# A change to a kernel

A Trainium2 kernel in Tile for eight cores. Each change is traced through the code before it is run; then its result is given, and at the end why.

## The reference

~~~python
import numpy as np
import jax
import jax.numpy as jnp
def _softmax(x, axis=-1):
    return jax.nn.softmax(x, axis=axis)
def _gelu(x):
    return jax.nn.gelu(x, approximate=True)
def _silu(x):
    return jax.nn.silu(x)
def _sigmoid(x):
    return jax.nn.sigmoid(x)
def _layernorm(x, axis=-1, eps=1e-05):
    m = jnp.mean(x, axis=axis, keepdims=True)
    v = jnp.var(x, axis=axis, keepdims=True)
    return (x - m) / jnp.sqrt(v + eps)
def _scatter_add(tgt, idx, src, axis=0):
    return tgt.at[idx].add(src)
def _segment_sum(src, seg, n):
    return jax.ops.segment_sum(src, seg, n)
kernel_name = 'mk_seq_postln_d1_jaxref_r8_3b742f'
def setup_float32(seed: int=0):
    np.random.seed(seed)
    _w = jnp.asarray
    def _L0_attn_setup():
        import jax, jax.numpy as jnp
        import numpy as np
        D_MODEL = 128
        N_HEADS = 16
        D_HEAD = D_MODEL // N_HEADS
        GN_EPS = 1e-05
        key = jax.random.key(0)
        ks = jax.random.split(key, 5)
        B, T = (2, 256)
        s = 1.0 / np.sqrt(D_MODEL)
        x = jax.random.normal(ks[0], (B, T, D_MODEL), dtype=jnp.float32)
        W_q = jax.random.normal(ks[1], (D_MODEL, D_MODEL), dtype=jnp.float32) * s
        W_k = jax.random.normal(ks[2], (D_MODEL, D_MODEL), dtype=jnp.float32) * s
        W_v = jax.random.normal(ks[3], (D_MODEL, D_MODEL), dtype=jnp.float32) * s
        W_o = jax.random.normal(ks[4], (D_MODEL, D_MODEL), dtype=jnp.float32) * s
        gn_weight = jnp.ones((D_MODEL,), dtype=jnp.float32)
        gn_bias = jnp.zeros((D_MODEL,), dtype=jnp.float32)
        return {'x': x, 'W_q': W_q, 'W_k': W_k, 'W_v': W_v, 'W_o': W_o, 'gn_weight': gn_weight, 'gn_bias': gn_bias}
    _L0_attn_in = _L0_attn_setup()
    def _L0_ffn_setup():
        import jax, jax.numpy as jnp
        import numpy as np
        TOP_K = 2
        NUM_EXPERTS = 8
        DIM = 128
        HIDDEN = 352
        BS, SLEN = (2, 128)
        def _grouped_ffn(x, w1, w2, w3, counts):
            num_experts = w1.shape[0]
            ends = jnp.cumsum(counts)
            starts = ends - counts
            t = jnp.arange(x.shape[0])
            out = jnp.zeros((x.shape[0], w2.shape[-1]), x.dtype)
            for e in range(num_experts):
                m = ((t >= starts[e]) & (t < ends[e])).astype(x.dtype)[:, None]
                xe = x * m
                h = jax.nn.silu(xe @ w1[e]) * (xe @ w3[e])
                out = out + h @ w2[e] * m
            return out
        key = jax.random.key(0)
        k = jax.random.split(key, 5)
        std = 0.02
        return {'x': jax.random.normal(k[0], (BS, SLEN, DIM), jnp.float32), 'gate_w': jax.random.normal(k[1], (NUM_EXPERTS, DIM), jnp.float32) * std, 'expert_bias': jnp.zeros((NUM_EXPERTS,), jnp.float32), 'w1': jax.random.normal(k[2], (NUM_EXPERTS, DIM, HIDDEN), jnp.float32) * std, 'w2': jax.random.normal(k[3], (NUM_EXPERTS, HIDDEN, DIM), jnp.float32) * std, 'w3': jax.random.normal(k[4], (NUM_EXPERTS, DIM, HIDDEN), jnp.float32) * std}
    _L0_ffn_in = _L0_ffn_setup()
    _d = {'L0_attn_x': _L0_attn_in['x'], 'L0_attn_W_q': _L0_attn_in['W_q'], 'L0_attn_W_k': _L0_attn_in['W_k'], 'L0_attn_W_v': _L0_attn_in['W_v'], 'L0_attn_W_o': _L0_attn_in['W_o'], 'L0_attn_gn_weight': _L0_attn_in['gn_weight'], 'L0_attn_gn_bias': _L0_attn_in['gn_bias'], 'L0_ffn_gate_w': _L0_ffn_in['gate_w'], 'L0_ffn_expert_bias': _L0_ffn_in['expert_bias'], 'L0_ffn_w1': _L0_ffn_in['w1'], 'L0_ffn_w2': _L0_ffn_in['w2'], 'L0_ffn_w3': _L0_ffn_in['w3']}
    _x0 = _d['L0_attn_x']
    _d['L0_attn_x'] = jax.random.normal(jax.random.fold_in(jax.random.key(0), 1), (2, 1024, 128), dtype=_x0.dtype)
    del _x0
    return _d
def reference_float32(L0_attn_x, L0_attn_W_q, L0_attn_W_k, L0_attn_W_v, L0_attn_W_o, L0_attn_gn_weight, L0_attn_gn_bias, L0_ffn_gate_w, L0_ffn_expert_bias, L0_ffn_w1, L0_ffn_w2, L0_ffn_w3):
    def _L0_attn_ref(x, W_q, W_k, W_v, W_o, gn_weight, gn_bias):
        import jax, jax.numpy as jnp
        import numpy as np
        D_MODEL = 128
        N_HEADS = 16
        D_HEAD = D_MODEL // N_HEADS
        GN_EPS = 1e-05
        B, T, _ = x.shape
        H, Dh = (N_HEADS, D_HEAD)
        q = (x @ W_q.T).reshape(B, T, H, Dh)
        k = (x @ W_k.T).reshape(B, T, H, Dh)
        v = (x @ W_v.T).reshape(B, T, H, Dh)
        gammas = jnp.asarray([1.0 - 2.0 ** (-5.0 - i) for i in range(H)], dtype=jnp.float32)
        idx = jnp.arange(T, dtype=jnp.float32)
        diff = idx[:, None] - idx[None, :]
        decay = jnp.where(diff >= 0, gammas[:, None, None] ** jnp.maximum(diff, 0.0), 0.0)
        scale = jnp.sqrt(jnp.asarray(Dh, dtype=x.dtype))
        qk = jnp.einsum('bthd,bshd->bhts', q, k)
        attn = qk * decay[None] / scale
        y = jnp.einsum('bhts,bshd->bthd', attn, v)
        yg = y.transpose(0, 2, 3, 1)
        mean = yg.mean(axis=(2, 3), keepdims=True)
        var = yg.var(axis=(2, 3), keepdims=True)
        yn = (yg - mean) / jnp.sqrt(var + GN_EPS)
        yn = yn * gn_weight.reshape(1, H, Dh, 1) + gn_bias.reshape(1, H, Dh, 1)
        y = yn.transpose(0, 3, 1, 2).reshape(B, T, H * Dh)
        return y @ W_o.T
    def _L0_ffn_ref(x, gate_w, expert_bias, w1, w2, w3):
        import jax, jax.numpy as jnp
        import numpy as np
        TOP_K = 2
        NUM_EXPERTS = 8
        DIM = 128
        HIDDEN = 352
        BS, SLEN = (2, 128)
        def _grouped_ffn(x, w1, w2, w3, counts):
            num_experts = w1.shape[0]
            ends = jnp.cumsum(counts)
            starts = ends - counts
            t = jnp.arange(x.shape[0])
            out = jnp.zeros((x.shape[0], w2.shape[-1]), x.dtype)
            for e in range(num_experts):
                m = ((t >= starts[e]) & (t < ends[e])).astype(x.dtype)[:, None]
                xe = x * m
                h = jax.nn.silu(xe @ w1[e]) * (xe @ w3[e])
                out = out + h @ w2[e] * m
            return out
        bs, slen, dim = x.shape
        num_experts = gate_w.shape[0]
        xf = x.reshape(bs * slen, dim)
        scores = jax.nn.softmax((xf @ gate_w.T).astype(jnp.float32), axis=-1)
        _, sel = jax.lax.top_k(scores + expert_bias, TOP_K)
        top_scores = jnp.take_along_axis(scores, sel, axis=1).reshape(-1)
        sel_flat = sel.reshape(-1)
        counts = jnp.zeros((num_experts,), jnp.int32).at[sel_flat].add(1)
        order = jnp.argsort(sel_flat, stable=True)
        top_scores_sorted = top_scores[order]
        token_idx = order // TOP_K
        routed = xf[token_idx] * top_scores_sorted[:, None].astype(xf.dtype)
        routed_out = _grouped_ffn(routed, w1, w2, w3, counts)
        out = jnp.zeros_like(xf).at[token_idx].add(routed_out)
        return out.reshape(bs, slen, dim)
    x = L0_attn_x
    x = _layernorm(x + _L0_attn_ref(x, L0_attn_W_q, L0_attn_W_k, L0_attn_W_v, L0_attn_W_o, L0_attn_gn_weight, L0_attn_gn_bias), axis=-1)
    x = _layernorm(x + _L0_ffn_ref(x, L0_ffn_gate_w, L0_ffn_expert_bias, L0_ffn_w1, L0_ffn_w2, L0_ffn_w3), axis=-1)
    return x
_drawn_inputs = setup_float32
def setup_float32(seed=0):
    import zlib
    import numpy as np
    out = dict(_drawn_inputs(seed))
    spreads = {'L0_attn_gn_weight': (1.0, 0.2),
     'L0_attn_gn_bias': (0.0, 0.1),
     'L0_ffn_expert_bias': (0.0, 0.8)}
    factors = {'L0_ffn_gate_w': 8.0, 'L0_ffn_w1': 8.0, 'L0_ffn_w2': 8.0, 'L0_ffn_w3': 8.0}
    for name, (base, spread) in spreads.items():
        noise = np.random.default_rng([zlib.crc32(name.encode()), seed]).standard_normal(out[name].shape)
        drawn = base * np.exp(spread * noise) if base else spread * noise
        out[name] = jnp.asarray(drawn.astype(out[name].dtype))
    for name, factor in factors.items():
        out[name] = (out[name] * factor).astype(out[name].dtype)
    return out
def setup_inputs():
    return {k: jnp.asarray(v).astype(jnp.bfloat16) for k, v in setup_float32(0).items()}
def reference(**inputs):
    out = reference_float32(**{k: v.astype(jnp.float32) for k, v in inputs.items()})
    return jax.tree.map(lambda v: v.astype(jnp.bfloat16), out)
~~~

## The kernel

This version passes the check below.

~~~python
import numpy as np
import ml_dtypes
import concourse.bass as bass
from concourse import mybir
BF = mybir.dt.bfloat16
F32 = mybir.dt.float32
ALU = mybir.AluOpType
ACTF = mybir.ActivationFunctionType
AX = mybir.AxisListType
H, DH, D, E, HID = 16, 8, 128, 8, 352
G8 = [list(range(8))]
def input_shard_spec():
    return {"L0_attn_x": ("core_a", ("core_b", "hbm"), None)}
def _pack(parts):
    cols, off, pos = [], {}, 0
    for name, a in parts:
        b = np.ascontiguousarray(a).view(np.uint16).reshape(128, -1)
        off[name] = (pos, b.shape[1], a.dtype == np.float32)
        pos += b.shape[1]
        cols.append(b)
    return np.ascontiguousarray(np.concatenate(cols, axis=1)).view(np.float32), off
def _consts():
    bf, f4 = ml_dtypes.bfloat16, np.float32
    gam = np.array([1.0 - 2.0 ** (-5.0 - i) for i in range(H)], dtype=np.float64)
    lg = np.log(gam)
    ch = np.arange(D)
    hh = ch // DH
    bm = (hh[:, None] == hh[None, :]).astype(np.float64)
    cm = np.eye(D) - 1.0 / D
    t = np.arange(256)
    dq = np.exp(lg[hh][:, None] * t[None, :])
    qm = ((ch[:, None] % 32) // 8 == np.arange(4)[None, :]).astype(np.float64)
    s = np.arange(128)
    dk = np.exp(-lg[None, None, :] * (s[:, None, None] + 128.0 * np.arange(2)[None, :, None]))
    wt = np.zeros((D, 8, 8))
    for p in range(8):
        for r in range(8):
            if r // 4 == p // 4 and r < p:
                wt[:, p, r] = np.exp(lg[hh] * 256.0 * (p - r))
    ss = np.arange(128) % 64
    cau = (np.arange(64)[None, :] >= ss[:, None]).astype(np.float64)
    t1 = _pack([("dk", dk.reshape(128, 32).astype(f4)), ("qm", qm.astype(f4)), ("dq", dq.astype(bf)), ("bm", bm.astype(bf))])
    t2 = _pack([("wt", wt.reshape(128, 64).astype(f4)), ("gm", (bm / 8192.0).astype(f4)), ("cau", cau.astype(bf)), ("cm", cm.astype(bf))])
    return t1, t2
def bc(ap, axis, n):
    a = ap.unsqueeze(axis)
    sh = list(a.shape)
    sh[axis] = n
    return a.to_broadcast(sh)
def kernel(tc, ins, outs):
    nc = tc.nc
    V, S, P, T, SP = nc.vector, nc.scalar, nc.gpsimd, nc.tensor, nc.sync
    ET = mybir.EngineType
    out = outs[0]
    (t1_np, o1), (t2_np, o2) = _consts()
    t1_d = nc.inline_tensor(t1_np, name="t1_tab")
    t2_d = nc.inline_tensor(t2_np, name="t2_tab")
    x = ins["L0_attn_x"].rearrange("b t c -> (b t) c")
    with tc.sbuf_pool(name="sb", bufs=1) as sb, tc.psum_pool(name="ps", bufs=1) as ps:
        def st(shape, dt, name):
            return sb.tile(shape, dt, name=name)
        def bank(tag, name, shape=(128, 512), dt=F32):
            return ps.tile(list(shape), dt, name=name, tag=tag)
        ug = st([128, 8, 8], F32, "ug")
        stall = st([128, 8, 4], F32, "stall")
        ev = [st([128, 8, 128], BF, f"ev{i}") for i in range(2)]
        with tc.collective(replica_groups=G8, shared_outs=[ug[:], stall[:], ev[0][:], ev[1][:]], sems=4) as cc, \
                tc.manual_schedule(engines={ET.PE, ET.Activation, ET.DVE, ET.SP}):
            sems = cc.sems
            S.preload_act_table_set("natural_log_exp_and_others")
            pidv = V.partition_id()
            xs0 = st([128, 2, 128], BF, "xs0")
            SP.dma_start(out=xs0[:], in_=x.rearrange("(i p) c -> p i c", p=128))
            wr = {k: st([128, 128], BF, "w" + k) for k in "qkvo"}
            t1 = st([128, t1_np.shape[1]], F32, "t1")
            t2 = st([128, t2_np.shape[1]], F32, "t2")
            def tab(tile, off, name):
                p, n, f = off[name]
                a = tile[:, p // 2:(p + n) // 2]
                return a if f else a.bitcast(BF)
            SP.dma_start(out=wr["k"][:], in_=ins["L0_attn_W_k"][:, :])
            SP.dma_start(out=wr["v"][:], in_=ins["L0_attn_W_v"][:, :])
            SP.dma_start(out=t1[:], in_=t1_d[:, :])
            SP.dma_start(out=wr["q"][:], in_=ins["L0_attn_W_q"][:, :])
            SP.dma_start(out=t2[:], in_=t2_d[:, :])
            SP.dma_start(out=wr["o"][:], in_=ins["L0_attn_W_o"][:, :])
            w1 = st([128, 8, HID], BF, "w1")
            w3 = st([128, 8, HID], BF, "w3")
            w2a = st([128, 8, 256], BF, "w2a")
            w2b = st([96, 8, 128], BF, "w2b")
            w1s, w3s, w2 = ins["L0_ffn_w1"].rearrange("e c h -> c e h"), ins["L0_ffn_w3"].rearrange("e c h -> c e h"), ins["L0_ffn_w2"]
            gw = st([8, 128], BF, "gw")
            gn = st([128, 2], BF, "gn")
            eb = st([128, 8], BF, "eb")
            SP.dma_start(out=gw[:], in_=ins["L0_ffn_gate_w"][:, :])
            SP.dma_start(out=gn[:, 0:1], in_=ins["L0_attn_gn_weight"][:].unsqueeze(1))
            SP.dma_start(out=gn[:, 1:2], in_=ins["L0_attn_gn_bias"][:].unsqueeze(1))
            SP.dma_start(out=eb[:], in_=ins["L0_ffn_expert_bias"][:].partition_broadcast(128))
            dk = tab(t1, o1, "dk").rearrange("p (c h) -> p c h", c=2)
            qm, dq, bm = (tab(t1, o1, n) for n in ("qm", "dq", "bm"))
            wtall, gmat, cau, cmat = (tab(t2, o2, n) for n in ("wt", "gm", "cau", "cm"))
            idt = st([128, 128], BF, "idt")
            ident = idt[:]
            P.memset(ident, 1.0)
            P.affine_select(out=ident, in_=ident, compare_op=ALU.is_equal, fill=0.0, base=0, pattern=[[-1, 128]], channel_multiplier=1)
            v4 = st([128, 2, 4, 4, 32], BF, "v4")
            V.memset(v4[:], 0.0)
            epsv = st([128, 2], F32, "epsv")
            V.memset(epsv[:, 0:1], 1e-5 * 1024)
            V.memset(epsv[:, 1:2], 0.0)
            epst = st([128, 1], F32, "epst")
            V.memset(epst[:], 1e-5)
            mh = st([128, 1], F32, "mh")
            V.memset(mh[:], -0.5)
            on = st([128, 128], BF, "on")
            V.memset(on[:], 1.0)
            tpx = bank("b0", "tpx", (128, 2, 128), BF)
            for i in range(2):
                T.transpose(tpx[:, i, :], xs0[:, i, :], ident)
            xT = st([128, 256], BF, "xT")
            V.tensor_copy(xT[:], tpx[:].rearrange("p i c -> p (i c)"))
            wT = {k: st([128, 128], BF, "wT" + k) for k in "kvq"}
            def wtrans(k, tag):
                tpw = bank(tag, "tp" + k, (128, 128), BF)
                T.transpose(tpw[:], wr[k][:], ident)
                return tpw
            tpk = wtrans("k", "b1")
            S.activation(wT["k"][:], tpk[:], ACTF.Copy)
            tpv = wtrans("v", "b2")
            S.activation(wT["v"][:], tpv[:], ACTF.Copy)
            Kp = bank("b1", "Kp", (128, 2, 128))
            Vp = bank("b2", "Vp", (128, 2, 128))
            for dst, k in ((Kp, "k"), (Vp, "v")):
                for i in range(2):
                    T.matmul(dst[:, i, :], xT[:, 128 * i:128 * i + 128], wT[k][:], start=True, stop=True)
            tpq = wtrans("q", "b6")
            kd = st([128, 2, 128], BF, "kd")
            vb = st([128, 2, 128], BF, "vb")
            V.tensor_tensor(kd[:].rearrange("p c (h d) -> p (c h) d", h=H), Kp[:].rearrange("p c (h d) -> p (c h) d", h=H),
                            bc(dk.rearrange("p c h -> p (c h)"), 2, DH), ALU.mult)
            V.tensor_copy(wT["q"][:], tpq[:])
            S.activation(vb[:], Vp[:], ACTF.Copy, scale=float(8.0 ** -0.5))
            for j in range(4):
                P.tensor_copy(v4[:, :, :, j, 8 * j:8 * j + 8], vb[:].rearrange("p c (g r) -> p c g r", g=4)[:, :, :, 8 * j:8 * j + 8])
            tk = bank("b3", "tk", (128, 2, 128), BF)
            for i in range(2):
                T.transpose(tk[:, i, :], kd[:, i, :], ident)
            qp = bank("b5", "qp", (128, 256))
            T.matmul(qp[:], wT["q"][:], xT[:], start=True, stop=True)
            up3 = bank("b7", "up3", (128, 128))
            T.matmul(up3[:], kd[:, 0, :], vb[:, 0, :], start=True, stop=False)
            T.matmul(up3[:], kd[:, 1, :], vb[:, 1, :], start=False, stop=True)
            up = bank("b0", "up", (128, 3, 128))
            T.matmul(up[:, 1, :], kd[:, 0, :], vb[:, 0, :], start=True, stop=True)
            T.matmul(up[:, 2, :], kd[:, 0, :], vb[:, 0, :], start=True, stop=False)
            T.matmul(up[:, 2, :], kd[0:64, 1, :], vb[0:64, 1, :], start=False, stop=True)
            T.matmul(up[:, 0, :], kd[0:64, 0, :], vb[0:64, 0, :], start=True, stop=True)
            gT = st([128, 8], BF, "gT")
            gtp = bank("b6", "gtp", (128, 8), BF)
            T.transpose(gtp[:], gw[:], ident[0:8, 0:8])
            kT = st([128, 256], BF, "kT")
            S.activation(kT[:], tk[:].rearrange("p i c -> p (i c)"), ACTF.Copy)
            qd = st([128, 256], BF, "qd")
            V.tensor_tensor(qd[:], qp[:], dq, ALU.mult)
            qe = st([128, 4, 256], BF, "qe")
            S.activation(qe[:, 3, :], qd[:], ACTF.Copy, scale=qm[:, 3:4])
            for j in (0, 1, 2):
                V.tensor_scalar(qe[:, j, :], qd[:], qm[:, j:j + 1], None, op0=ALU.mult)
            um = st([128, 128], F32, "um")
            V.tensor_tensor(um[:], up3[:], bm, ALU.mult)
            uc = st([128, 8], F32, "uc")
            V.tensor_reduce(uc[:], um[:].rearrange("p (h d) -> p d h", h=H), AX.X, ALU.add)
            n0 = cc.remote_dma_broadcast_einops(ug[:], uc[:], remote_sem=sems[0], repeat="R p f -> S p R f")
            upr = st([128, 3, 128], BF, "upr")
            cs = st([128, 3, 128], BF, "cs")
            S.activation(upr[:], up[:], ACTF.Copy)
            P.tensor_tensor(cs[:], upr[:], bc(bm, 1, 3), ALU.mult)
            S.activation(gT[:], gtp[:], ACTF.Copy)
            pg = [bank(f"b{1 + g}", f"pg{g}", (128, 2, 4, 64)) for g in range(4)]
            pb = [st([128, 2, 4, 64], BF, f"pb{g}") for g in range(4)]
            pr = [st([128, 2, 4, 64], BF, f"pr{g}") for g in range(3)]
            for c in range(2):
                for g in range(4):
                    for hf in range(2):
                        o = 128 * c + 64 * hf
                        T.matmul(pg[g][64 * hf:64 * hf + 64, c], kT[32 * g:32 * g + 32, o:o + 64], qe[32 * g:32 * g + 32, :, o:o + 64],
                                 start=True, stop=True, tile_position=(32 * g, 64 * hf))
            def pmask(g, src, eng=V):
                eng.tensor_tensor(pb[g][:].rearrange("p c j t -> p (c j) t"), src[:].rearrange("p c j t -> p (c j) t"), bc(cau, 1, 8), ALU.mult)
            rx = st([128, 144], BF, "rx")
            P.tensor_copy(rx[:, 0:128], cmat)
            cgp = bank("b7", "cgp", (128, 8))
            T.matmul(cgp[:], cmat, gT[:], start=True, stop=True)
            for n_, g in enumerate((2, 3, 1)):
                S.activation(pr[n_][:], pg[g][:], ACTF.Copy)
                if n_ == 0:
                    S.activation(rx[:, 128:136], cgp[:], ACTF.Copy)
            S.dma_start(out=w1[:, 0:4, :], in_=w1s[:, 0:4, :])
            S.dma_start(out=w3[:, 0:4, :], in_=w3s[:, 0:4, :])
            pmask(0, pg[0])
            pmask(2, pr[0], P)
            cc.wait_inc(sems[0], n0, acquire=[ug[:]])
            sw = st([128, 8, 8], F32, "sw")
            V.tensor_tensor(sw[:], ug[:], bc(wtall[:, bass.ds(pidv * 8, 8)], 2, 8), ALU.mult)
            s0 = st([128, 8], F32, "s0")
            V.tensor_reduce(s0[:], sw[:].rearrange("p r d -> p d r"), AX.X, ALU.add)
            sbk = st([128, 16, 8], BF, "sbk")
            V.tensor_tensor(sbk[:], bm.rearrange("p (h d) -> p h d", h=H), bc(s0[:], 1, H), ALU.mult)
            V.tensor_tensor(rx[:, 136:144], cgp[:], rx[:, 128:136], ALU.subtract)
            pmask(3, pr[1])
            pmask(1, pr[2])
            y = [bank(f"b{5 + hf}", f"y{hf}", (128, 2, 64)) for hf in range(2)]
            qdv = qd[:].rearrange("p (c f t) -> p c f t", c=2, f=2)
            def ymm(gs):
                for c in range(2):
                    for j in range(4):
                        for g in gs:
                            for hf in range(2):
                                T.matmul(y[hf][32 * g:32 * g + 32, c, :], v4[64 * hf:64 * hf + 64, c, g, j, :], pb[g][64 * hf:64 * hf + 64, c, j, :],
                                         start=(c == 0 and j == 0), stop=False, skip_group_check=True, tile_position=(64 * hf, 32 * g))
            ymm((0,))
            wo = bank("b0", "wo", (128, 136))
            T.matmul(wo[:, 128:136], wr["o"][:], rx[:, 136:144], start=True, stop=False, skip_group_check=True)
            T.matmul(wo[:], wr["o"][:], rx[:, 0:136], start=False, stop=True, skip_group_check=True)
            ymm((1, 2, 3))
            for hf in range(2):
                T.matmul(y[hf][:], sbk[:].rearrange("p h d -> p (h d)"), qdv[:, :, hf, :], start=False, stop=False, skip_group_check=True)
            T.matmul(y[0][:, 1, :], cs[:, 1, :], qdv[:, 1, 0, :], start=False, stop=True, skip_group_check=True)
            T.matmul(y[1][:, 0, :], cs[:, 0, :], qdv[:, 0, 1, :], start=False, stop=True, skip_group_check=True)
            T.matmul(y[1][:, 1, :], cs[:, 2, :], qdv[:, 1, 1, :], start=False, stop=True, skip_group_check=True)
            woc = st([128, 144], BF, "woc")
            wog = st([128, 144], BF, "wog")
            S.activation(woc[:, 0:136], wo[:], ACTF.Copy)
            V.tensor_scalar(wog[:, 0:136], wo[:], gn[:, 0:1], None, op0=ALU.mult)
            V.tensor_tensor(woc[:, 136:144], wo[:, 128:136], woc[:, 128:136], ALU.subtract)
            V.scalar_tensor_tensor(wog[:, 136:144], wo[:, 128:136], gn[:, 0:1], wog[:, 128:136], op0=ALU.mult, op1=ALU.subtract)
            sg = st([128, 4], F32, "sg")
            ysb = st([128, 2, 2, 64], BF, "ysb")
            jk = st([128, 2, 64], BF, "jk")
            jk1 = st([128, 2, 64], BF, "jk1")
            S.activation(ysb[:, :, 0, :], y[0][:], ACTF.Copy, accum_out=sg[:, 2:3])
            S.activation(jk[:], y[0][:], ACTF.Square, accum_out=sg[:, 0:1])
            V.tensor_scalar(ysb[:, :, 1, :], y[1][:], 1.0, None, op0=ALU.mult, op1=ALU.add, accum_out=sg[:, 3:4])
            V.scalar_tensor_tensor(jk1[:], y[1][:], 1.0, ysb[:, :, 1, :], op0=ALU.mult, op1=ALU.mult, accum_out=sg[:, 1:2])
            n1 = cc.remote_dma_broadcast_einops(stall[:], sg[:], remote_sem=sems[1], repeat="R p f -> S p R f")
            gnb = st([128, 128], BF, "gnb")
            V.tensor_scalar(gnb[:], on[:], gn[:, 1:2], None, op0=ALU.mult)
            mv = bank("b3", "mv", (128, 2))
            T.matmul(mv[:], gmat, epsv[:], start=True, stop=False)
            R = [bank(f"b{1 + i}", f"R{i}", (128, 128)) for i in range(2)]
            lgt = bank("b4", "lgt", (128, 2, 8))
            def racc(lhs, rhs, first=False, last=False):
                for i in range(2):
                    T.matmul(R[i][:], lhs(i), rhs[:, 0:128], start=first, stop=last, skip_group_check=True)
                for i in range(2):
                    T.matmul(lgt[:, i, :], lhs(i), rhs[:, 136:144], start=(first and i == 0), stop=False, skip_group_check=True)
                    T.matmul(lgt[:, i, :], lhs(i), rhs[:, 128:136], start=False, stop=last, skip_group_check=True)
            racc(lambda i: xT[:, 128 * i:128 * i + 128], rx, first=True)
            cc.wait_inc(sems[1], n1, acquire=[stall[:]])
            red = st([128, 2], F32, "red")
            V.tensor_reduce(red[:], stall[:, bass.ds((pidv // 4) * 4, 4), :].rearrange("p r (f a) -> p f r a", f=2), AX.XY, ALU.add)
            T.matmul(mv[:], gmat, red[:], start=False, stop=True)
            racc(lambda i: gnb[:], woc)
            warm = bank("b7", "warm", (128, 512))
            def heat(n):
                for _ in range(n):
                    T.matmul(warm[:, 0:128], idt[:], on[:], start=True, stop=True, skip_group_check=True)
            heat(6)
            nv = st([128, 1], F32, "nv")
            V.tensor_scalar(nv[:], mv[:, 1:2], mv[:, 1:2], mv[:, 0:1], op0=ALU.mult, op1=ALU.subtract)
            lv = st([128, 1], F32, "lv")
            rs_ = st([128, 1], F32, "rs_")
            S.activation(lv[:], nv[:], ACTF.Ln, scale=-1.0)
            S.activation(rs_[:], lv[:], ACTF.Exp, scale=-0.5)
            S.dma_start(out=w2a[:], in_=w2[:, 0:256, :].rearrange("e (p k) d -> p e (k d)", k=2))
            S.dma_start(out=w1[:, 4:8, :], in_=w1s[:, 4:8, :])
            S.dma_start(out=w3[:, 4:8, :], in_=w3s[:, 4:8, :])
            S.dma_start(out=w2b[:], in_=w2[:, 256:352, :].rearrange("e p d -> p e d"))
            yn = st([128, 256], BF, "yn")
            V.tensor_scalar(yn[:], ysb[:].rearrange("p c f t -> p (c f t)"), mv[:, 1:2], rs_[:], op0=ALU.subtract, op1=ALU.mult)
            racc(lambda i: yn[:, 128 * i:128 * i + 128], wog, last=True)
            heat(27)
            ssq = st([128, 4], F32, "ssq")
            jk2 = st([128, 128], BF, "jk2")
            b6r = st([128, 6], F32, "b6r")
            mx = st([128, 2], F32, "mx")
            le = st([128, 2, 8], F32, "le")
            ex = st([128, 2, 8], F32, "ex")
            den = st([128, 2], F32, "den")
            S.activation(jk2[:], R[0][:], ACTF.Square, scale=float(128.0 ** -0.5), accum_out=ssq[:, 3:4])
            V.bn_stats(b6r[:], R[1][:])
            V.tensor_reduce(mx[:], lgt[:], AX.X, ALU.max)
            V.bn_aggr(ssq[:, 1:3], b6r[:])
            V.tensor_tensor(le[:], lgt[:], bc(mx[:], 2, 8), ALU.subtract)
            lss = st([128, 2], F32, "lss")
            rstd = st([128, 2], F32, "rstd")
            S.activation(lss[:], ssq[:, 2:4], ACTF.Ln, bias=epst[:])
            S.activation(rstd[:], lss[:], ACTF.Exp, scale=-0.5)
            for i in range(2):
                S.activation(ex[:, i, :], le[:, i, :], ACTF.Exp, scale=rstd[:, 1 - i:2 - i], accum_out=den[:, i:i + 1])
            S.preload_act_table(ACTF.Silu)
            bi = st([128, 2, 8], F32, "bi")
            m8 = st([128, 2, 8], F32, "m8")
            sx = st([128, 2, 8], F32, "sx")
            cf = st([128, 2, 8], F32, "cf")
            fac = st([128, 2], F32, "fac")
            x2 = st([128, 2, 128], BF, "x2")
            dg = st([128, 2, 8, 128], BF, "dg")
            xe = st([128, 2, 8, 128], BF, "xe")
            def resid(i):
                V.tensor_scalar(x2[:, i, :], R[i][:], rstd[:, 1 - i:2 - i], None, op0=ALU.mult)
            resid(0)
            def route_steps(i):
                yield V.scalar_tensor_tensor(bi[:, i, :], eb[:], den[:, i:i + 1], ex[:, i, :], op0=ALU.mult, op1=ALU.add)
                yield V.reciprocal(fac[:, i:i + 1], den[:, i:i + 1])
                yield V.max(m8[:, i, :], bi[:, i, :])
                yield V.scalar_tensor_tensor(sx[:, i, :], bi[:, i, :], m8[:, i, 1:2], ex[:, i, :], op0=ALU.is_ge, op1=ALU.mult)
            def diag2(i, e):
                V.tensor_scalar(dg[:, i, e, :], ident, sx[:, i, e:e + 1], fac[:, i:i + 1], op0=ALU.mult, op1=ALU.mult)
            def diag(i, e, eng=V):
                eng.tensor_scalar(dg[:, i, e, :], ident, cf[:, i, e:e + 1], None, op0=ALU.mult)
            held = []
            def evac(eng):
                i, a, b, xp = held.pop(0)
                if eng is S:
                    S.activation(xe[:, i, a:b, :], xp[:], ACTF.Copy)
                else:
                    eng.tensor_copy(xe[:, i, a:b, :], xp[:])
            def expand(i, a, b, tag, eng=S):
                xp = bank(tag, "xp", (128, b - a, 128))
                T.matmul(xp[:], x2[:, i, :], dg[:, i, a:b, :], start=True, stop=True)
                held.append((i, a, b, xp))
                if eng is not None:
                    evac(eng)
            list(route_steps(0))
            for e in (0, 1):
                diag2(0, e)
            V.tensor_scalar(cf[:, 0, :], sx[:, 0, :], fac[:, 0:1], None, op0=ALU.mult)
            for e in (2, 3):
                diag(0, e)
            for e in (6, 7):
                diag(0, e, P)
            resid(1)
            for e in (4, 5):
                diag(0, e)
            expand(0, 0, 1, "b5")
            expand(0, 1, 2, "b6")
            O = [bank("b7", "O0", (128, 128)), bank("b0", "O1", (128, 128))]
            nblk = 0
            pend = []
            later = []
            def drain(p):
                i, blk, w, hh, last = p
                for m, (e, k) in enumerate(blk):
                    wd = w2b[:, e, :] if k == 2 else w2a[:, e, 128 * k:128 * k + 128]
                    T.matmul(O[i][:], hh[0:w, m, :], wd, start=False, stop=(last and m == len(blk) - 1))
                if last:
                    stats2(i)
            ln2 = {}
            def stats2(i):
                b6 = st([128, 6], F32, f"b6_{i}")
                b2 = st([128, 2], F32, f"b2_{i}")
                r2 = st([128, 2], F32, f"r2_{i}")
                V.bn_stats(b6[:], O[i][:])
                V.bn_aggr(b2[:], b6[:])
                if i == 0:
                    P.tensor_scalar(r2[:, 0:1], b2[:, 1:2], 1e-5, None, op0=ALU.add)
                    P.tensor_tensor(r2[:, 1:2], r2[:, 0:1], mh[:], ALU.pow)
                    P.tensor_scalar(r2[:, 0:1], b2[:, 0:1], r2[:, 1:2], -1.0, op0=ALU.mult, op1=ALU.mult)
                else:
                    S.activation(r2[:, 1:2], b2[:, 1:2], ACTF.Abs_reciprocal_sqrt, bias=epst[:])
                ln2[i] = (b2, r2)
            def send(i):
                b2, r2 = ln2[i]
                fo = st([128, 128], BF, f"fo{i}")
                if i == 0:
                    S.activation(fo[:], O[i][:], ACTF.Identity, scale=r2[:, 1:2], bias=r2[:, 0:1])
                else:
                    V.tensor_scalar(fo[:], O[i][:], b2[:, 0:1], r2[:, 1:2], op0=ALU.subtract, op1=ALU.mult)
                n = cc.remote_dma_broadcast_einops(ev[i][:], fo[:], remote_sem=sems[2 + i], repeat="R p f -> S p R f")
                cc.wait_inc(sems[2 + i], n, acquire=[ev[i][:]])
                SP.dma_start(out=out.rearrange("b t c -> (b t) c").rearrange("(r i p) c -> i p r c", r=8, i=2, p=128)[i], in_=ev[i][:])
            def gate_up(i, blk, w, par, mid=None):
                gp = bank(f"b{1 + 2 * par}", "gp", (128, 4, 128))
                upp = bank(f"b{2 + 2 * par}", "upp", (128, 4, 128))
                for dst, wgt in ((gp, w1), (upp, w3)):
                    for m, (e, k) in enumerate(blk):
                        ws = wgt[:, e, 256:352] if k == 2 else wgt[:, e, k:256:2]
                        T.matmul(dst[0:w, m, :], ws, xe[:, i, e, :], start=True, stop=True)
                    if mid is not None and dst is gp:
                        mid()
                return gp, upp
            r1 = route_steps(1)
            def first_half():
                expand(0, 2, 4, "b0", V)
                next(r1)
                next(r1)
            for n in range(12):
                i, q, b_ = n // 6, (n // 3) % 2, n % 3
                blk = ([(4 * q + a, k) for a in (0, 1) for k in (0, 1)], [(4 * q + a, k) for a in (2, 3) for k in (0, 1)], [(4 * q + a, 2) for a in range(4)])[b_]
                w = 96 if b_ == 2 else 128
                gp, upp = gate_up(i, blk, w, n % 3, first_half if n == 0 else None)
                if n == 0:
                    expand(0, 4, 6, "b7", V)
                    next(r1)
                if n == 1:
                    expand(0, 6, 8, "b0", None)
                if n == 2:
                    T.matmul(O[0][:], ident, x2[:, 0, :], start=True, stop=False)
                if n in (3, 4, 5, 7):
                    a = {3: 0, 4: 6, 5: 2, 7: 4}[n]
                    expand(1, a, a + 2, "b0", None)
                if n == 8:
                    T.matmul(O[1][:], ident, x2[:, 1, :], start=True, stop=False)
                sg_ = sb.tile([128, 4, 128], BF, name="sg_", tag="sg_", bufs=3)
                hh = sb.tile([128, 4, 128], BF, name="hh", tag="hh", bufs=4)
                hs = [(0, 2), (2, 4)] if n in (0, 11) else [(0, 4)]
                for a, b in hs:
                    S.activation(sg_[0:w, a:b], gp[0:w, a:b], ACTF.Silu)
                    V.tensor_tensor(hh[0:w, a:b], upp[0:w, a:b], sg_[0:w, a:b], ALU.mult)
                    if n == 0 and a == 0:
                        next(r1)
                if n == 0:
                    V.tensor_scalar(cf[:, 1, :], sx[:, 1, :], fac[:, 1:2], None, op0=ALU.mult)
                    for e in range(6):
                        diag(1, e, P)
                if n in (1, 3, 4, 5, 7):
                    evac(S)
                if n in (1, 2):
                    diag(1, 5 + n)
                if n == 9:
                    send(0)
                pend.append((i, blk, w, hh, n in (5, 11)))
                if len(pend) > 2:
                    drain(pend.pop(0))
            S.preload_act_table(ACTF.Abs_reciprocal_sqrt)
            while pend:
                drain(pend.pop(0))
            send(1)
~~~

## The check

Each version is built for the chip and then run in the instruction-level simulator with its race detector on. The run must end, and the outputs must be finite and agree with the reference within bounds. A version can fail by a data race, a semaphore race, a deadlock, NaN or inf, wrong values, a read of memory that it has not written, or a refusal by the build. The simulator fills memory that was never written with NaN and refuses most reads of bytes that still belong to an earlier tile. Tile gives a tile its slot at its first write; tiles of one tag take their slots in the order in which the code first writes them, while other ready work may be reordered; a deadlock over slots is found when the kernel is built.

## Change 1, to the kernel above

~~~diff
--- before.py
+++ after.py
@@ -2,6 +2,7 @@
 import ml_dtypes
 import concourse.bass as bass
 from concourse import mybir
+from concourse.replica_groups import CoreAddress, get_dma_mask_from_physical, logical_to_physical_core_id
 BF = mybir.dt.bfloat16
 F32 = mybir.dt.float32
 ALU = mybir.AluOpType
@@ -63,8 +64,9 @@
             return ps.tile(list(shape), dt, name=name, tag=tag)
         ug = st([128, 8, 8], F32, "ug")
         stall = st([128, 8, 4], F32, "stall")
-        ev = [st([128, 8, 128], BF, f"ev{i}") for i in range(2)]
-        with tc.collective(replica_groups=G8, shared_outs=[ug[:], stall[:], ev[0][:], ev[1][:]], sems=4) as cc, \
+        ev = [nc.dram_tensor(f"ev{i}", [8, 128, 128], BF) for i in range(2)]
+        evs = [e[:, :, :] for e in ev]
+        with tc.collective(replica_groups=G8, shared_outs=[ug[:], stall[:], *evs], sems=4) as cc, \
                 tc.manual_schedule(engines={ET.PE, ET.Activation, ET.DVE, ET.SP}):
             sems = cc.sems
             S.preload_act_table_set("natural_log_exp_and_others")
@@ -376,10 +378,24 @@
                 if i == 0:
                     S.activation(fo[:], O[i][:], ACTF.Identity, scale=r2[:, 1:2], bias=r2[:, 0:1])
                 else:
-                    V.tensor_scalar(fo[:], O[i][:], b2[:, 0:1], r2[:, 1:2], op0=ALU.subtract, op1=ALU.mult)
-                n = cc.remote_dma_broadcast_einops(ev[i][:], fo[:], remote_sem=sems[2 + i], repeat="R p f -> S p R f")
-                cc.wait_inc(sems[2 + i], n, acquire=[ev[i][:]])
-                SP.dma_start(out=out.rearrange("b t c -> (b t) c").rearrange("(r i p) c -> i p r c", r=8, i=2, p=128)[i], in_=ev[i][:])
+                    oc = st([128, 128], F32, "oc")
+                    V.tensor_scalar(oc[:], O[i][:], b2[:, 0:1], None, op0=ALU.subtract)
+                    V.tensor_scalar(fo[:], oc[:], r2[:, 1:2], None, op0=ALU.mult)
+                gather(i, fo)
+            def gather(i, fo):
+                rows = out.rearrange("b t c -> (b t) c").rearrange("(r i p) c -> i r p c", r=8, i=2, p=128)[i]
+                SP.dma_start(out=rows[0], in_=fo[:])
+                for arm in tc.SwitchCoreId([ET.Pool], n=128):
+                    me = arm.logical % 8
+                    home = logical_to_physical_core_id(arm.logical - me, 0)
+                    if me == 0:
+                        got = sum(bin(get_dma_mask_from_physical(logical_to_physical_core_id(arm.logical + r, 0), home)).count("1") for r in range(1, 8))
+                        cc.wait_inc(sems[2 + i], got, acquire=[evs[i]])
+                    else:
+                        at = CoreAddress.from_physical(home)
+                        cc.remote_dma(ev[i][me, :, :], fo[:], remote_sem=sems[2 + i], pid=at.pnc, routing_id=at.rid,
+                                      dma_engine_mask=get_dma_mask_from_physical(arm.pa.phys, home))
+                SP.dma_start(out=rows[1:8], in_=ev[i][1:8, :, :])
             def gate_up(i, blk, w, par, mid=None):
                 gp = bank(f"b{1 + 2 * par}", "gp", (128, 4, 128))
                 upp = bank(f"b{2 + 2 * par}", "upp", (128, 4, 128))
@@ -428,7 +444,7 @@
                     evac(S)
                 if n in (1, 2):
                     diag(1, 5 + n)
-                if n == 9:
+                if n == 10:
                     send(0)
                 pend.append((i, blk, w, hh, n in (5, 11)))
                 if len(pend) > 2:
~~~

### Trace

1. Hunks in order.
 - Import: `CoreAddress`, `get_dma_mask_from_physical`, `logical_to_physical_core_id`.
 - `ev`: two SBUF tiles [128, 8, 128] become DRAM tensors [8, 128, 128] in bf16; `evs` are their views, passed in `shared_outs`.
 - `send`: for i == 1 one VectorE instruction becomes two through a new F32 tile `oc` [128, 128]. The broadcast, its wait and the output DMA become `gather`, with `sems[2 + i]`, a `SwitchCoreId` on Pool and two SP DMAs.
 - `send(0)` moves from n == 9 to n == 10.

2. Space and names. Per partition, `ev` gave back 2 × 8 × 128 × 2 = 4096 bytes of SBUF, and `oc` takes 512, so SBUF use falls. No PSUM tag changes. `oc` is requested only when i == 1, once.

3. The split arithmetic. `oc = O[1] - b2[:, 0:1]` reads one PSUM tensor, with an F32 SBUF pointer scalar. Then `fo = oc * r2[:, 1:2]` reads `oc` and a scalar in SBUF, every operand starting at partition 0. Is the second instruction safe straight behind the first? The Trainium skill warns in its VectorE page that the pipeline flush does not make a same-engine read-after-write safe. Here both go through the tile `oc`, so the read-after-write dependency is tracked and carries the needed semaphore. The value is (O − mean) · rstd, as before, with the intermediate kept in F32.

4. The moved `send(0)`. `drain` pops when `len(pend) > 2`: n = 2 drains block 0, n = 7 drains block 5, whose `last` flag runs `stats2(0)`. So `ln2[0]` exists from the end of n = 7, and n = 10 comes later. `O[0]` lives in b7, and no later `bank("b7", ...)` follows. `O[1]` in b0 is started at n == 8, its own bank. The move is harmless.

5. Shapes in `gather`. `rows` is [8, 128, 128] for a given i. `rows[0]` takes `fo` [128, 128]; `rows[1:8]` takes `ev[i][1:8, :, :]`, both [7, 128, 128] bf16. Row 0 and rows 1 to 7 do not overlap. A DMA between DRAM tensors is legal, and so is one from SBUF to DRAM.

6. Semaphore count on core 0. Senders are me = 1..7, each writing `ev[i][me, :, :]` at `home`. Core 0 computes `got` as the sum over r = 1..7 of the set bits of the mask from core r to `home`. A sender uses `get_dma_mask_from_physical(arm.pa.phys, home)`, the same function with its own physical address. If each selected engine posts one increment, seven senders give exactly `got`; the definition of `remote_dma` is left out, so that unit is not confirmed by a line. `sems[2]` serves i = 0 and `sems[3]` i = 1, so increments of the two gathers cannot mix. Inside one gather the wait asks for the whole total, so partial arrivals from one sender cannot stand in for another.

7. Could the wait deadlock? On core 0 the Pool arm waits until all seven peers have sent. Each peer sends once its `fo` is ready, without waiting for core 0's gather. The earlier exchanges through `sems[0]` and `sems[1]` are complete before any `fo` exists. Pool's `stats2(0)` instructions come before `send(0)`, and no Pool compute that another engine still needs follows it: `stats2(1)` takes the i != 0 branch on S. The wait graph has no cycle.

8. Ordering on core 0 between arrivals and the last DMA. `cc.wait_inc(..., acquire=[evs[i]])` runs within the Pool switch, and `SP.dma_start(out=rows[1:8], in_=ev[i][1:8, :, :])` reads the tensor it acquires. That names the dependency, as the former wait did with `ev[i][:]`. Core 0's slots 1 to 7 are all written by peers, and slot 0 is not read. Core 0's output is therefore complete: `rows[0]` is its own block and `rows[1:8]` the peers' blocks.

9. The other cores. Take core 3: me = 3, so the arm does only the `remote_dma` to core 0's `ev[i][3]`. The two SP lines stand outside the switch and run on it all the same. The first puts core 3's block into row block 0, where core 0's block belongs. The second reads core 3's own `ev[i][1:8]`. Who writes those bytes on core 3? The destination of every `remote_dma` is `home`, which is core 0 for all arms of the group. No memset touches `ev`, and the old broadcast, whose `S` dimension filled every core's copy, is gone. So nobody writes them.

10. Consequence. On cores 1 to 7, 7 × 128 × 128 elements of `ev[i]` are still the NaN fill, and the DMA into `out` reads them, for i = 0 first. Does any wait or condition skip this DMA on those cores? Nothing printed does: `SP.dma_start(out=rows[1:8], ...)` has no `me == 0` guard.

11. Is the output on cores 1 to 7 part of what is compared? The kernel before wrote the full output on each core, and `input_shard_spec` names only the input. Which cores' `out` is compared is not printed. If only core 0's is read, and the copied NaN is not itself noticed, step 8 gives a correct result. The evidence on the page is that seven cores read NaN where they delivered the full result.

12. Weighing. The arithmetic, the move, the counts and the waits hold on core 0. The certain defect, on every schedule, is the NaN fill read for `out` on seven cores, met first in `send(0)`. The NaN should be seen as a non-finite output rather than as a refused access, since `ev` is a plain DRAM tensor and no earlier tile owns its bytes. The forecast is NaN, with real doubt over whether outputs beyond core 0 count.

Verdict before the run: it produces NaN or inf (chance of passing: 45 in 100).

### Result

The version produced NaN or inf.

~~~text
concourse.bass_interp.WorkerFailure: Worker process crashed during simulation: 2 (exit code 1), 3 (exit code 1), 4 (exit code 1), 5 (exit code 1), 6 (exit code 1), 7 (exit code 1), 8 (exit code 1)
Worker 2 raised bass_rust.NonfiniteError: ev0 has 114688 nan elements, 100%
(The other workers' errors are in this exception's `raised`, and on stderr.)
~~~

## Trying a fix

Steps 9 and 10 found it: `rows[1:8]` is copied with no `me == 0` guard. Worker 2's 114688 nan elements of `ev0` are 7 × 128 × 128, the slots nobody fills there; the seven workers 2 to 8 are likely cores 1 to 7. Pool's home arm must own that copy.

~~~diff
--- before.py
+++ after.py
@@ -392,9 +392,9 @@
                         got = sum(bin(get_dma_mask_from_physical(logical_to_physical_core_id(arm.logical + r, 0), home)).count("1") for r in range(1, 8))
                         cc.wait_inc(sems[2 + i], got, acquire=[evs[i]])
+                        P.dma_start(out=rows[1:8], in_=ev[i][1:8, :, :])
                     else:
                         at = CoreAddress.from_physical(home)
                         cc.remote_dma(ev[i][me, :, :], fo[:], remote_sem=sems[2 + i], pid=at.pnc, routing_id=at.rid,
                                       dma_engine_mask=get_dma_mask_from_physical(arm.pa.phys, home))
-                SP.dma_start(out=rows[1:8], in_=ev[i][1:8, :, :])
             def gate_up(i, blk, w, par, mid=None):
                 gp = bank(f"b{1 + 2 * par}", "gp", (128, 4, 128))
~~~

Only the home core now reads `ev[i][1:8]`, inside the arm that declares its count, so the read waits for all seven senders and the other cores touch no unwritten slot. SBUF space and counts do not change. The copy moves to Pool's queue, which the switch already includes. The open risk is that cores 1 to 7 leave rows 1 to 7 of `out` unwritten; if their outputs are compared, the run still fails. Chance of passing: 77 in 100.

The patched version passed the check.

The pass bears out the cause: with the copy in the `me == 0` arm, no core reads slots that nobody fills (not run on a chip). This removes the read of unfilled slots and keeps the gather, its order and its count; it gives up SP as the copy's issuer. The `me == 0` guard removes the read, not the move to Pool's queue. Rows 1 to 7 of `out` stay unfilled on cores 1 to 7, so the patch does not give back the full output on every core. `SP.dma_start(out=rows[0], in_=fo[:])` still runs on every core.

## Why change 1 failed

The deciding rule comes from the code and the message: a core-local DRAM buffer needs a writer on each core that reads it. No wait could help, since no core sends to cores 1 to 7, and `cc.wait_inc` only declares a count and brings no data. The old broadcast protected this read by filling `ev` on every core.

On a chip only the checker objects: seven cores would copy leftover HBM bytes into rows that the patched version leaves unwritten there too, while core 0's rows are complete (not run).

The trace in hindsight. The forecast was right. Step 9 decided it, and step 10 gave the element count. Step 7 is false in "the Pool arm waits until all seven peers have sent": `cc.wait_inc` executes nothing and holds no engine; only the later DMA that reads `ev[i]`, and the end of the kernel, wait. Step 8 is false in the same way where it says that `cc.wait_inc` "runs within the Pool switch". Step 12 is false in "seen as a non-finite output": the message names the source `ev0`, not `out`. Recounted and correct: 4096 and 512 bytes, the drains at n = 2 and n = 7, seven senders. Step 6 rested on the unseen increment unit of `remote_dma`; the patched version keeps that count and passes. Step 11's doubt is settled in part: the patched version fills only row block 0 on cores 1 to 7, so the rest there is likely not compared.

To carry over. When a broadcast to all cores becomes a gather to one, check that each core reads only slots of the gathered buffer that something fills on that core, since lines after a core switch run on all of them.
